# A change to a kernel

A Trainium2 kernel in Tile for eight cores. Each change is traced through the code before it is run; then its result is given, and at the end why.

## The inputs

From the reference program:

~~~python
kernel_name = 'mk_xattn_seq_d1_seqx_r4_1e631f'
~~~

The reference program's inputs, by name, type and shape, before any split over the cores:

~~~text
x: bfloat16 [32, 256, 256]
ctx_768: bfloat16 [32, 256, 192]
L0_xattn_ln1_g: bfloat16 [256]
L0_xattn_ln1_b: bfloat16 [256]
L0_xattn_ln2_g: bfloat16 [256]
L0_xattn_ln2_b: bfloat16 [256]
L0_xattn_ln3_g: bfloat16 [256]
L0_xattn_ln3_b: bfloat16 [256]
L0_xattn_sa_wq: bfloat16 [256, 1024]
L0_xattn_sa_wk: bfloat16 [256, 1024]
L0_xattn_sa_wv: bfloat16 [256, 1024]
L0_xattn_sa_wo: bfloat16 [1024, 256]
L0_xattn_sa_bo: bfloat16 [256]
L0_xattn_ca_wq: bfloat16 [256, 1024]
L0_xattn_ca_wk: bfloat16 [192, 1024]
L0_xattn_ca_wv: bfloat16 [192, 1024]
L0_xattn_ca_wo: bfloat16 [1024, 256]
L0_xattn_ca_bo: bfloat16 [256]
L0_xattn_ff_w1: bfloat16 [256, 2048]
L0_xattn_ff_b1: bfloat16 [2048]
L0_xattn_ff_w2: bfloat16 [1024, 256]
L0_xattn_ff_b2: bfloat16 [256]
~~~

## The kernel

This version passes the check below.

~~~python
import concourse.bass as bass
import concourse.tile as tile
from concourse import mybir
from concourse.masks import make_identity
BF = mybir.dt.bfloat16
F32 = mybir.dt.float32
ACTF = mybir.ActivationFunctionType
OP = mybir.AluOpType
AX = mybir.AxisListType
NB = 4
P = 128
GROUPS = [list(range(8))]
def input_shard_spec():
    s = (("core_a", "core_b", "hbm"), None, None)
    return {"x": s, "ctx_768": s}
def kernel(tc, ins, outs):
    nc = tc.nc
    I = {k.replace("L0_xattn_", ""): v for k, v in ins.items()}
    out = outs[0]
    V, A, T, G = nc.vector, nc.scalar, nc.tensor, nc.gpsimd
    out_v = out[:, :, :].rearrange("(r b) (p i) d -> b p r (i d)", b=NB, i=2)
    from contextlib import ExitStack
    with ExitStack() as es:
        const = es.enter_context(tc.sbuf_pool(name="const", bufs=1))
        work = es.enter_context(tc.sbuf_pool(name="work", bufs=2))
        ptp = es.enter_context(tc.sbuf_pool(name="ptp", bufs=4))
        ps_s = es.enter_context(tc.psum_pool(name="ps_s", bufs=2))
        ps_o = es.enter_context(tc.psum_pool(name="ps_o", bufs=2))
        ps_m = es.enter_context(tc.psum_pool(name="ps_m", bufs=2))
        xin = [const.tile([P, 2, 256], BF, name=f"xin{b}") for b in range(NB)]
        cin = [const.tile([P, 2, 192], BF, name=f"cin{b}") for b in range(NB)]
        def load_x(b):
            nc.sync.dma_start(out=xin[b][:], in_=I["x"][b].rearrange("(p i) d -> p i d", i=2))
        def load_c(b):
            nc.sync.dma_start(out=cin[b][:], in_=I["ctx_768"][b].rearrange("(p i) d -> p i d", i=2))
        def wload(name, kp, eng):
            w = I[name]
            K, N = w.shape
            t = const.tile([kp, K // kp, N], BF, name="w_" + name)
            eng.dma_start(out=t[:], in_=w[:, :].rearrange("(k p) n -> p k n", p=kp))
            return t
        load_x(0)
        vec = const.tile([28, P], BF, name="vec")
        for n, nm in enumerate(["ln1_g", "ln1_b", "ln2_g", "ln2_b", "ln3_g", "ln3_b"]):
            A.dma_start(out=vec[2 * n : 2 * n + 2, :], in_=I[nm][:].rearrange("(k p) -> k p", p=P))
        A.dma_start(out=vec[12:28, :], in_=I["ff_b1"][:].rearrange("(k p) -> k p", p=P))
        wq = wload("sa_wq", P, nc.sync)
        wk = wload("sa_wk", P, A)
        wv = wload("sa_wv", P, nc.sync)
        load_c(0)
        load_x(1)
        bob = {}
        for nm in ("sa_bo", "ca_bo", "ff_b2"):
            t = const.tile([P, 256], BF, name="b_" + nm)
            nc.sync.dma_start(out=t[:], in_=I[nm][:].partition_broadcast(P))
            bob[nm] = t
        wo = wload("sa_wo", P, nc.sync)
        cwk = wload("ca_wk", 96, A)
        cwv = wload("ca_wv", 96, nc.sync)
        cwq = wload("ca_wq", P, A)
        cwo = wload("ca_wo", P, nc.sync)
        w1 = wload("ff_w1", P, A)
        w2 = wload("ff_w2", P, nc.sync)
        for b in range(1, NB):
            load_c(b)
            if b > 1:
                load_x(b)
        ident = const.tile([P, P], BF, name="ident")
        make_identity(nc, ident[:])
        cols = const.tile([P, 28], F32, name="cols")
        pv = ps_m.tile([P, 28], BF, name="pm")
        T.transpose(pv[:], vec[:], ident[:28, :28])
        V.tensor_copy(cols[:], pv[:])
        mhalf = const.tile([P, 2], F32, name="mhalf")
        G.memset(mhalf[:], -0.5)
        vaug = {}
        for w in ("s", "c"):
            for n in range(2):
                t = const.tile([P, 2, 16, 65], BF, name=f"vaug{w}{n}")
                G.memset(t[:, :, :, 64:65], 1.0)
                vaug[w, n] = t
        rz = const.tile([P, 2, NB, 2, 16], F32, name="rz")
        def layernorm_T(x, gi, tag):
            st = work.tile([P, 2, 6], F32, name="st")
            mv = work.tile([P, 2, 2], F32, name="mv")
            for i in range(2):
                V.bn_stats(st[:, i, :], x[:, i, :])
                V.bn_aggr(mv[:, i, :], st[:, i, :])
            rs = work.tile([P, 2], F32, name="rs")
            G.tensor_scalar_add(rs[:], mv[:, :, 1], 1e-5)
            G.tensor_tensor(rs[:], rs[:], mhalf[:], op=OP.pow)
            xn = work.tile([P, 2, 256], BF, name="xn")
            for i in range(2):
                V.tensor_scalar(xn[:, i, :], x[:, i, :], mv[:, i, 0:1], rs[:, i : i + 1], op0=OP.subtract, op1=OP.mult)
            pt = ps_m.tile([P, 2, 256], BF, name="pm")
            for k in range(2):
                for i in range(2):
                    T.transpose(pt[:, k, i * P : (i + 1) * P], xn[:, i, k * P : (k + 1) * P], ident[:])
            hT = work.tile([P, 2, 256], BF, name="hT" + tag)
            for k in range(2):
                V.tensor_scalar(hT[:, k, :], pt[:, k, :], cols[:, gi + k : gi + k + 1], cols[:, gi + 2 + k : gi + 3 + k], op0=OP.mult, op1=OP.add)
            return hT
        def proj_T(w, hT, name, kp, evac):
            t = work.tile([P, 8, 256], BF, name=name)
            for m2 in range(4):
                ps = ps_m.tile([P, 2, 256], F32, name="pm")
                for j in range(2):
                    m = 2 * m2 + j
                    for k in range(2):
                        T.matmul(ps[:, j, :], lhsT=w[:, k, m * P : (m + 1) * P], rhs=hT[:kp, k, :], start=k == 0, stop=k == 1)
                evac(t[:, 2 * m2 : 2 * m2 + 2, :], ps[:])
            return t
        def proj_V(w, hT, t, kp, evac):
            for i in range(2):
                for n in range(2):
                    ps = ps_m.tile([P, 8, 64], F32, name="pm")
                    for k in range(2):
                        T.matmul(ps[:].rearrange("p a b -> p (a b)"), lhsT=hT[:kp, k, i * P : (i + 1) * P], rhs=w[:, k, n * 512 : (n + 1) * 512], start=k == 0, stop=k == 1)
                    evac(t[:, i, n * 8 : (n + 1) * 8, 0:64], ps[:])
        def dve(o, i):
            V.tensor_copy(o, i)
        def act(o, i):
            A.copy(o, i)
        def attention(a, b, qT, kT, va):
            osb = work.tile([P, 2, 1024], BF, name="osb")
            oT = work.tile([P, 8, 256], BF, name="oT")
            for g in range(4):
                po = [ps_o.tile([P, 4, 65], F32, name="po") for _ in range(2)]
                for mm in range(2):
                    m = 2 * g + mm
                    ps = ps_s.tile([P, 2, 2, 256], F32, name="ps")
                    for jt in range(2):
                        for h in range(2):
                            T.matmul(ps[:, h, jt, :], lhsT=kT[h * 64 : h * 64 + 64, m, jt * P : (jt + 1) * P], rhs=qT[h * 64 : h * 64 + 64, m, :], start=True, stop=True)
                    pT = ptp.tile([P, 2, 2, 256], BF, name="pT")
                    A.activation(pT[:], ps[:], ACTF.Exp, scale=0.125)
                    for i in range(2):
                        for h in range(2):
                            for jt in range(2):
                                T.matmul(po[i][:, 2 * mm + h, :], lhsT=pT[:, h, jt, i * P : (i + 1) * P], rhs=va[:, jt, 2 * m + h, :], start=jt == 0, stop=jt == 1)
                for i in range(2):
                    r = rz[:, a, b, i, 4 * g : 4 * g + 4]
                    V.reciprocal(r, po[i][:, :, 64])
                    V.tensor_tensor(osb[:, i, g * 256 : (g + 1) * 256].rearrange("p (h d) -> p h d", d=64), po[i][:, :, 0:64], r.unsqueeze(2).to_broadcast([P, 4, 64]), op=OP.mult)
                if g % 2 == 1:
                    hf = g // 2
                    pt = ps_m.tile([P, 4, 256], BF, name="pm")
                    for m4 in range(4):
                        for i in range(2):
                            T.transpose(pt[:, m4, i * P : (i + 1) * P], osb[:, i, (hf * 4 + m4) * P : (hf * 4 + m4 + 1) * P], ident[:])
                    V.tensor_copy(oT[:, hf * 4 : hf * 4 + 4, :], pt[:])
            return oT
        def out_proj(aT, w, res, name, dt):
            ps = ps_m.tile([P, 2, 256], F32, name="pm")
            for i in range(2):
                for m in range(8):
                    T.matmul(ps[:, i, :], lhsT=aT[:, m, i * P : (i + 1) * P], rhs=w[:, m, :], start=m == 0, stop=m == 7)
            y = work.tile([P, 2, 256], dt, name=name)
            V.tensor_tensor(y[:], ps[:], res[:], op=OP.add)
            return y
        def add_bias(x, bias, name, dt):
            t = work.tile([P, 2, 256], dt, name=name)
            for i in range(2):
                G.tensor_tensor(t[:, i, :], x[:, i, :], bias[:], op=OP.add)
            return t
        every = [const.tile([P, 8, 512], BF, name=f"every{b}") for b in range(NB)]
        for b in range(NB):
            x0 = xin[b]
            hT = layernorm_T(x0, 0, "1")
            xb = add_bias(x0, bob["sa_bo"], "xb0", F32)
            qT = proj_T(wq, hT, "qT", P, dve)
            kT = proj_T(wk, hT, "kT", P, act)
            va = vaug["s", b % 2]
            proj_V(wv, hT, va, P, act)
            oT = attention(0, b, qT, kT, va)
            x1 = out_proj(oT, wo, xb, "x1", F32)
            ptc = ps_m.tile([96, 2, 256], BF, name="pm")
            for k in range(2):
                for i in range(2):
                    T.transpose(ptc[:, k, i * P : (i + 1) * P], cin[b][:, i, k * 96 : (k + 1) * 96], ident[:])
            cT = work.tile([96, 2, 256], BF, name="cT")
            V.tensor_copy(cT[:], ptc[:])
            ckT = proj_T(cwk, cT, "ckT", 96, act)
            cva = vaug["c", b % 2]
            proj_V(cwv, cT, cva, 96, act)
            hT = layernorm_T(x1, 4, "2")
            xb = add_bias(x1, bob["ca_bo"], "xb1", F32)
            cqT = proj_T(cwq, hT, "cqT", P, dve)
            oT = attention(1, b, cqT, ckT, cva)
            x2 = out_proj(oT, cwo, xb, "x2", F32)
            hT = layernorm_T(x2, 8, "3")
            xb = add_bias(x2, bob["ff_b2"], "xb2", F32)
            gT = work.tile([P, 8, 256], BF, name="gT")
            for m in range(8):
                pg = ps_m.tile([P, 2, 256], F32, name="pm")
                for j, mm in enumerate((m + 8, m)):
                    for k in range(2):
                        T.matmul(pg[:, j, :], lhsT=w1[:, k, mm * P : (mm + 1) * P], rhs=hT[:, k, :], start=k == 0, stop=k == 1)
                ge = ptp.tile([P, 256], BF, name="ge")
                A.activation(ge[:], pg[:, 0, :], ACTF.Gelu, bias=cols[:, 12 + 8 + m : 13 + 8 + m])
                V.scalar_tensor_tensor(gT[:, m, :], pg[:, 1, :], cols[:, 12 + m : 13 + m], ge[:], op0=OP.add, op1=OP.mult)
            y = out_proj(gT, w2, xb, "y", BF)
            with tc.collective(replica_groups=GROUPS, shared_outs=[every[b][:]], sems=1) as cc:
                (recv,) = cc.sems
                inc = cc.remote_dma_broadcast_einops(every[b][:], y[:].rearrange("p i d -> p (i d)"), remote_sem=recv, repeat="R p f -> S p R f")
                cc.wait_inc(recv, inc, acquire=[every[b][:]])
            nc.sync.dma_start(out=out_v[b], in_=every[b][:])
~~~

## The check

Each version is built for the chip and then run in the instruction-level simulator with its race detector on. The run must end, and the outputs must be finite and agree with the reference within bounds. A version can fail by a data race, a semaphore race, a deadlock, NaN or inf, wrong values, a read of memory that it has not written, or a refusal by the build. The simulator fills memory that was never written with NaN and refuses most reads of bytes that still belong to an earlier tile. Tile gives a tile its slot at its first write; tiles of one tag take their slots in the order in which the code first writes them, while other ready work may be reordered; a deadlock over slots is found when the kernel is built.

## Change 1, to the kernel above

~~~diff
--- before.py
+++ after.py
@@ -6,7 +6,7 @@
 F32 = mybir.dt.float32
 ACTF = mybir.ActivationFunctionType
 OP = mybir.AluOpType
-AX = mybir.AxisListType
+ET = mybir.EngineType
 NB = 4
 P = 128
 GROUPS = [list(range(8))]
@@ -27,64 +27,75 @@
         ps_s = es.enter_context(tc.psum_pool(name="ps_s", bufs=2))
         ps_o = es.enter_context(tc.psum_pool(name="ps_o", bufs=2))
         ps_m = es.enter_context(tc.psum_pool(name="ps_m", bufs=2))
-        xin = [const.tile([P, 2, 256], BF, name=f"xin{b}") for b in range(NB)]
-        cin = [const.tile([P, 2, 192], BF, name=f"cin{b}") for b in range(NB)]
-        def load_x(b):
-            nc.sync.dma_start(out=xin[b][:], in_=I["x"][b].rearrange("(p i) d -> p i d", i=2))
-        def load_c(b):
-            nc.sync.dma_start(out=cin[b][:], in_=I["ctx_768"][b].rearrange("(p i) d -> p i d", i=2))
+        xin = const.tile([P, NB, 2, 256], BF, name="xin")
+        cin = const.tile([P, NB, 2, 192], BF, name="cin")
+        x_v = I["x"][:, :, :].rearrange("b (p i) d -> p b (i d)", i=2)
+        c_v = I["ctx_768"][:, :, :].rearrange("b (p i) d -> p b (i d)", i=2)
+        def load_x(a, z):
+            nc.sync.dma_start(out=xin[:, a:z].rearrange("p b i d -> p b (i d)"), in_=x_v[:, a:z])
         def wload(name, kp, eng):
             w = I[name]
             K, N = w.shape
             t = const.tile([kp, K // kp, N], BF, name="w_" + name)
             eng.dma_start(out=t[:], in_=w[:, :].rearrange("(k p) n -> p k n", p=kp))
             return t
-        load_x(0)
-        vec = const.tile([28, P], BF, name="vec")
-        for n, nm in enumerate(["ln1_g", "ln1_b", "ln2_g", "ln2_b", "ln3_g", "ln3_b"]):
-            A.dma_start(out=vec[2 * n : 2 * n + 2, :], in_=I[nm][:].rearrange("(k p) -> k p", p=P))
-        A.dma_start(out=vec[12:28, :], in_=I["ff_b1"][:].rearrange("(k p) -> k p", p=P))
+        vec1 = const.tile([4, P], BF, name="vec1")
+        vec2 = const.tile([24, P], BF, name="vec2")
+        def load_vec(dst, nm):
+            A.dma_start(out=dst, in_=I[nm][:].rearrange("(k p) -> k p", p=P))
+        load_x(0, 1)
+        load_vec(vec1[0:2, :], "ln1_g")
         wq = wload("sa_wq", P, nc.sync)
-        wk = wload("sa_wk", P, A)
+        load_vec(vec1[2:4, :], "ln1_b")
+        wk = wload("sa_wk", P, nc.sync)
         wv = wload("sa_wv", P, nc.sync)
-        load_c(0)
-        load_x(1)
+        load_x(1, 4)
+        nc.sync.dma_start(out=cin[:].rearrange("p b i d -> p b (i d)"), in_=c_v)
         bob = {}
-        for nm in ("sa_bo", "ca_bo", "ff_b2"):
+        def load_bias(nm):
             t = const.tile([P, 256], BF, name="b_" + nm)
-            nc.sync.dma_start(out=t[:], in_=I[nm][:].partition_broadcast(P))
+            A.dma_start(out=t[:], in_=I[nm][:].partition_broadcast(P))
             bob[nm] = t
+        load_bias("sa_bo")
+        cwk = wload("ca_wk", 96, nc.sync)
+        cwv = wload("ca_wv", 96, nc.sync)
         wo = wload("sa_wo", P, nc.sync)
-        cwk = wload("ca_wk", 96, A)
-        cwv = wload("ca_wv", 96, nc.sync)
-        cwq = wload("ca_wq", P, A)
+        load_vec(vec2[0:2, :], "ln2_g")
+        load_vec(vec2[2:4, :], "ln2_b")
+        cwq = wload("ca_wq", P, nc.sync)
+        load_bias("ca_bo")
         cwo = wload("ca_wo", P, nc.sync)
-        w1 = wload("ff_w1", P, A)
+        load_vec(vec2[4:6, :], "ln3_g")
+        load_vec(vec2[6:8, :], "ln3_b")
+        load_vec(vec2[8:24, :], "ff_b1")
+        load_bias("ff_b2")
+        w1 = wload("ff_w1", P, nc.sync)
         w2 = wload("ff_w2", P, nc.sync)
-        for b in range(1, NB):
-            load_c(b)
-            if b > 1:
-                load_x(b)
         ident = const.tile([P, P], BF, name="ident")
         make_identity(nc, ident[:])
-        cols = const.tile([P, 28], F32, name="cols")
-        pv = ps_m.tile([P, 28], BF, name="pm")
-        T.transpose(pv[:], vec[:], ident[:28, :28])
-        V.tensor_copy(cols[:], pv[:])
         mhalf = const.tile([P, 2], F32, name="mhalf")
         G.memset(mhalf[:], -0.5)
+        cols1 = const.tile([P, 4], F32, name="cols1")
+        cols2 = const.tile([P, 24], F32, name="cols2")
         vaug = {}
         for w in ("s", "c"):
             for n in range(2):
                 t = const.tile([P, 2, 16, 65], BF, name=f"vaug{w}{n}")
                 G.memset(t[:, :, :, 64:65], 1.0)
                 vaug[w, n] = t
-        rz = const.tile([P, 2, NB, 2, 16], F32, name="rz")
-        def layernorm_T(x, gi, tag):
+        rz = const.tile([P, 2, NB, 4, 2, 4], F32, name="rz")
+        every = [const.tile([P, 8, 512], BF, name=f"every{b}") for b in range(NB)]
+        S = [dict() for _ in range(NB)]
+        def vec_cols(dst, src, n):
+            pv = ps_m.tile([P, 24], BF, name="pm")
+            T.transpose(pv[:, :n], src[:], ident[:n, :n])
+            V.tensor_copy(dst[:], pv[:, :n])
+        def ln_stats(x):
             st = work.tile([P, 2, 6], F32, name="st")
             mv = work.tile([P, 2, 2], F32, name="mv")
             for i in range(2):
                 V.bn_stats(st[:, i, :], x[:, i, :])
+            for i in range(2):
                 V.bn_aggr(mv[:, i, :], st[:, i, :])
             rs = work.tile([P, 2], F32, name="rs")
             G.tensor_scalar_add(rs[:], mv[:, :, 1], 1e-5)
@@ -92,116 +103,219 @@
             xn = work.tile([P, 2, 256], BF, name="xn")
             for i in range(2):
                 V.tensor_scalar(xn[:, i, :], x[:, i, :], mv[:, i, 0:1], rs[:, i : i + 1], op0=OP.subtract, op1=OP.mult)
+            return xn
+        def ln_T(xn, c, gi, tag):
             pt = ps_m.tile([P, 2, 256], BF, name="pm")
             for k in range(2):
                 for i in range(2):
                     T.transpose(pt[:, k, i * P : (i + 1) * P], xn[:, i, k * P : (k + 1) * P], ident[:])
             hT = work.tile([P, 2, 256], BF, name="hT" + tag)
             for k in range(2):
-                V.tensor_scalar(hT[:, k, :], pt[:, k, :], cols[:, gi + k : gi + k + 1], cols[:, gi + 2 + k : gi + 3 + k], op0=OP.mult, op1=OP.add)
+                V.tensor_scalar(hT[:, k, :], pt[:, k, :], c[:, gi + k : gi + k + 1], c[:, gi + 2 + k : gi + 3 + k], op0=OP.mult, op1=OP.add)
             return hT
-        def proj_T(w, hT, name, kp, evac):
-            t = work.tile([P, 8, 256], BF, name=name)
-            for m2 in range(4):
+        def evac(eng, o, i):
+            if eng == "a":
+                A.copy(o, i)
+            else:
+                V.tensor_copy(o, i)
+        def add_bias(x, bias, name):
+            t = work.tile([P, 2, 256], F32, name=name)
+            for i in range(2):
+                G.tensor_tensor(t[:, i, :], x[:, i, :], bias[:], op=OP.add)
+            return t
+        def c_projT(b, key, src, w, kp, c, eng):
+            def f():
+                hT = S[b][src]
                 ps = ps_m.tile([P, 2, 256], F32, name="pm")
                 for j in range(2):
-                    m = 2 * m2 + j
+                    m = 2 * c + j
                     for k in range(2):
                         T.matmul(ps[:, j, :], lhsT=w[:, k, m * P : (m + 1) * P], rhs=hT[:kp, k, :], start=k == 0, stop=k == 1)
-                evac(t[:, 2 * m2 : 2 * m2 + 2, :], ps[:])
-            return t
-        def proj_V(w, hT, t, kp, evac):
-            for i in range(2):
-                for n in range(2):
-                    ps = ps_m.tile([P, 8, 64], F32, name="pm")
-                    for k in range(2):
-                        T.matmul(ps[:].rearrange("p a b -> p (a b)"), lhsT=hT[:kp, k, i * P : (i + 1) * P], rhs=w[:, k, n * 512 : (n + 1) * 512], start=k == 0, stop=k == 1)
-                    evac(t[:, i, n * 8 : (n + 1) * 8, 0:64], ps[:])
-        def dve(o, i):
-            V.tensor_copy(o, i)
-        def act(o, i):
-            A.copy(o, i)
-        def attention(a, b, qT, kT, va):
-            osb = work.tile([P, 2, 1024], BF, name="osb")
-            oT = work.tile([P, 8, 256], BF, name="oT")
-            for g in range(4):
-                po = [ps_o.tile([P, 4, 65], F32, name="po") for _ in range(2)]
-                for mm in range(2):
-                    m = 2 * g + mm
-                    ps = ps_s.tile([P, 2, 2, 256], F32, name="ps")
-                    for jt in range(2):
-                        for h in range(2):
-                            T.matmul(ps[:, h, jt, :], lhsT=kT[h * 64 : h * 64 + 64, m, jt * P : (jt + 1) * P], rhs=qT[h * 64 : h * 64 + 64, m, :], start=True, stop=True)
-                    pT = ptp.tile([P, 2, 2, 256], BF, name="pT")
-                    A.activation(pT[:], ps[:], ACTF.Exp, scale=0.125)
+                t = work.tile([P, 2, 256], BF, name=f"{key}{c}")
+                evac(eng, t[:], ps[:])
+                S[b][key, c] = t
+            return (2, f)
+        def c_projV(b, a, src, w, kp, i, n, eng):
+            def f():
+                hT = S[b][src]
+                t = vaug[a, b % 2]
+                ps = ps_m.tile([P, 8, 64], F32, name="pm")
+                for k in range(2):
+                    T.matmul(ps[:].rearrange("p a b -> p (a b)"), lhsT=hT[:kp, k, i * P : (i + 1) * P], rhs=w[:, k, n * 512 : (n + 1) * 512], start=k == 0, stop=k == 1)
+                evac(eng, t[:, i, n * 8 : (n + 1) * 8, 0:64], ps[:])
+            return (2, f)
+        def c_ln1(b):
+            def f():
+                x = xin[:, b]
+                S[b]["xn1"] = ln_stats(x)
+                S[b]["xb0"] = add_bias(x, bob["sa_bo"], "xb0")
+            return (0, f)
+        def c_lnT(b, src, dst, c, gi):
+            def f():
+                S[b][dst] = ln_T(S[b][src], c, gi, dst)
+            return (1.2, f)
+        def c_ctxT(b):
+            def f():
+                ptc = ps_m.tile([96, 2, 256], BF, name="pm")
+                for k in range(2):
                     for i in range(2):
-                        for h in range(2):
-                            for jt in range(2):
-                                T.matmul(po[i][:, 2 * mm + h, :], lhsT=pT[:, h, jt, i * P : (i + 1) * P], rhs=va[:, jt, 2 * m + h, :], start=jt == 0, stop=jt == 1)
-                for i in range(2):
-                    r = rz[:, a, b, i, 4 * g : 4 * g + 4]
-                    V.reciprocal(r, po[i][:, :, 64])
-                    V.tensor_tensor(osb[:, i, g * 256 : (g + 1) * 256].rearrange("p (h d) -> p h d", d=64), po[i][:, :, 0:64], r.unsqueeze(2).to_broadcast([P, 4, 64]), op=OP.mult)
-                if g % 2 == 1:
-                    hf = g // 2
-                    pt = ps_m.tile([P, 4, 256], BF, name="pm")
-                    for m4 in range(4):
-                        for i in range(2):
-                            T.transpose(pt[:, m4, i * P : (i + 1) * P], osb[:, i, (hf * 4 + m4) * P : (hf * 4 + m4 + 1) * P], ident[:])
-                    V.tensor_copy(oT[:, hf * 4 : hf * 4 + 4, :], pt[:])
-            return oT
-        def out_proj(aT, w, res, name, dt):
+                        T.transpose(ptc[:, k, i * P : (i + 1) * P], cin[:, b, i, k * 96 : (k + 1) * 96], ident[:])
+                cT = work.tile([96, 2, 256], BF, name="cT")
+                V.tensor_copy(cT[:], ptc[:])
+                S[b]["cT"] = cT
+            return (1.2, f)
+        def c_oT(a, b, g):
+            def f():
+                osb = S[b]["osb", a, g]
+                pt = ps_m.tile([P, 2, 256], BF, name="pm")
+                for m in range(2):
+                    for i in range(2):
+                        T.transpose(pt[:, m, i * P : (i + 1) * P], osb[:, i, m * P : (m + 1) * P], ident[:])
+                t = work.tile([P, 2, 256], BF, name=f"oT{g}")
+                V.tensor_copy(t[:], pt[:])
+                S[b]["oT", a, g] = t
+            return (1.0, f)
+        def mm_out(b, lhs, w, res, name, dt):
             ps = ps_m.tile([P, 2, 256], F32, name="pm")
             for i in range(2):
                 for m in range(8):
-                    T.matmul(ps[:, i, :], lhsT=aT[:, m, i * P : (i + 1) * P], rhs=w[:, m, :], start=m == 0, stop=m == 7)
+                    T.matmul(ps[:, i, :], lhsT=lhs(m)[:, i * P : (i + 1) * P], rhs=w[:, m, :], start=m == 0, stop=m == 7)
             y = work.tile([P, 2, 256], dt, name=name)
-            V.tensor_tensor(y[:], ps[:], res[:], op=OP.add)
+            V.tensor_tensor(y[:], ps[:], S[b][res][:], op=OP.add)
             return y
-        def add_bias(x, bias, name, dt):
-            t = work.tile([P, 2, 256], dt, name=name)
-            for i in range(2):
-                G.tensor_tensor(t[:, i, :], x[:, i, :], bias[:], op=OP.add)
-            return t
-        every = [const.tile([P, 8, 512], BF, name=f"every{b}") for b in range(NB)]
-        for b in range(NB):
-            x0 = xin[b]
-            hT = layernorm_T(x0, 0, "1")
-            xb = add_bias(x0, bob["sa_bo"], "xb0", F32)
-            qT = proj_T(wq, hT, "qT", P, dve)
-            kT = proj_T(wk, hT, "kT", P, act)
-            va = vaug["s", b % 2]
-            proj_V(wv, hT, va, P, act)
-            oT = attention(0, b, qT, kT, va)
-            x1 = out_proj(oT, wo, xb, "x1", F32)
-            ptc = ps_m.tile([96, 2, 256], BF, name="pm")
-            for k in range(2):
-                for i in range(2):
-                    T.transpose(ptc[:, k, i * P : (i + 1) * P], cin[b][:, i, k * 96 : (k + 1) * 96], ident[:])
-            cT = work.tile([96, 2, 256], BF, name="cT")
-            V.tensor_copy(cT[:], ptc[:])
-            ckT = proj_T(cwk, cT, "ckT", 96, act)
-            cva = vaug["c", b % 2]
-            proj_V(cwv, cT, cva, 96, act)
-            hT = layernorm_T(x1, 4, "2")
-            xb = add_bias(x1, bob["ca_bo"], "xb1", F32)
-            cqT = proj_T(cwq, hT, "cqT", P, dve)
-            oT = attention(1, b, cqT, ckT, cva)
-            x2 = out_proj(oT, cwo, xb, "x2", F32)
-            hT = layernorm_T(x2, 8, "3")
-            xb = add_bias(x2, bob["ff_b2"], "xb2", F32)
-            gT = work.tile([P, 8, 256], BF, name="gT")
-            for m in range(8):
+        def c_oproj(a, b):
+            def f():
+                w, bias, res, xo, xbn = ((wo, "ca_bo", "xb0", "xn2", "xb1"), (cwo, "ff_b2", "xb1", "xn3", "xb2"))[a]
+                x1 = mm_out(b, lambda m: S[b]["oT", a, m // 2][:, m % 2, :], w, res, f"x{a + 1}", F32)
+                S[b][xo] = ln_stats(x1)
+                S[b][xbn] = add_bias(x1, bob[bias], xbn)
+            return (8, f)
+        def c_ff1(b, m):
+            def f():
+                if m == 0:
+                    S[b]["gT"] = [work.tile([P, 256], BF, name=f"gT{q}") for q in range(8)]
+                hT = S[b]["hT3"]
                 pg = ps_m.tile([P, 2, 256], F32, name="pm")
                 for j, mm in enumerate((m + 8, m)):
                     for k in range(2):
                         T.matmul(pg[:, j, :], lhsT=w1[:, k, mm * P : (mm + 1) * P], rhs=hT[:, k, :], start=k == 0, stop=k == 1)
                 ge = ptp.tile([P, 256], BF, name="ge")
-                A.activation(ge[:], pg[:, 0, :], ACTF.Gelu, bias=cols[:, 12 + 8 + m : 13 + 8 + m])
-                V.scalar_tensor_tensor(gT[:, m, :], pg[:, 1, :], cols[:, 12 + m : 13 + m], ge[:], op0=OP.add, op1=OP.mult)
-            y = out_proj(gT, w2, xb, "y", BF)
-            with tc.collective(replica_groups=GROUPS, shared_outs=[every[b][:]], sems=1) as cc:
-                (recv,) = cc.sems
-                inc = cc.remote_dma_broadcast_einops(every[b][:], y[:].rearrange("p i d -> p (i d)"), remote_sem=recv, repeat="R p f -> S p R f")
-                cc.wait_inc(recv, inc, acquire=[every[b][:]])
-            nc.sync.dma_start(out=out_v[b], in_=every[b][:])
+                A.activation(ge[:], pg[:, 0, :], ACTF.Gelu, bias=cols2[:, 8 + 8 + m : 9 + 8 + m])
+                V.scalar_tensor_tensor(S[b]["gT"][m][:], pg[:, 1, :], cols2[:, 8 + m : 9 + m], ge[:], op0=OP.add, op1=OP.mult)
+            return (2, f)
+        def c_ff2(b):
+            def f():
+                y = mm_out(b, lambda m: S[b]["gT"][m], w2, "xb2", "y", BF)
+                with tc.collective(replica_groups=GROUPS, shared_outs=[every[b][:]], sems=1) as cc:
+                    (recv,) = cc.sems
+                    inc = cc.remote_dma_broadcast_einops(every[b][:], y[:].rearrange("p i d -> p (i d)"), remote_sem=recv, repeat="R p f -> S p R f")
+                    cc.wait_inc(recv, inc, acquire=[every[b][:]])
+                nc.sync.dma_start(out=out_v[b], in_=every[b][:])
+            return (8, f)
+        def scores(a, b, g):
+            q, k = (("q", "k"), ("cq", "ck"))[a]
+            qT, kT = S[b][q, g], S[b][k, g]
+            pTs = []
+            pss = []
+            for mm in range(2):
+                ps = ps_s.tile([P, 2, 2, 256], F32, name="ps")
+                for jt in range(2):
+                    for h in range(2):
+                        T.matmul(ps[:, h, jt, :], lhsT=kT[h * 64 : h * 64 + 64, mm, jt * P : (jt + 1) * P], rhs=qT[h * 64 : h * 64 + 64, mm, :], start=True, stop=True)
+                pss.append(ps)
+            for mm in range(2):
+                pT = ptp.tile([P, 2, 2, 256], BF, name="pT")
+                A.activation(pT[:], pss[mm][:], ACTF.Exp, scale=0.125)
+                pTs.append(pT)
+            return pTs
+        def av(a, b, g, pTs):
+            va = vaug["sc"[a], b % 2]
+            osb = work.tile([P, 2, 256], BF, name="osb")
+            for i in range(2):
+                po = ps_o.tile([P, 4, 65], F32, name="po")
+                for mm in range(2):
+                    for h in range(2):
+                        for jt in range(2):
+                            T.matmul(po[:, 2 * mm + h, :], lhsT=pTs[mm][:, h, jt, i * P : (i + 1) * P], rhs=va[:, jt, 4 * g + 2 * mm + h, :], start=jt == 0, stop=jt == 1)
+                r = rz[:, a, b, g, i, :]
+                V.reciprocal(r, po[:, :, 64])
+                V.tensor_tensor(osb[:, i, :].rearrange("p (h d) -> p h d", d=64), po[:, :, 0:64], r.unsqueeze(2).to_broadcast([P, 4, 64]), op=OP.mult)
+            S[b]["osb", a, g] = osb
+        def qk(b, c):
+            return [c_projT(b, "q", "hT1", wq, P, c, "v"), c_projT(b, "k", "hT1", wk, P, c, "a")]
+        def vv(b, n):
+            return [c_projV(b, "s", "hT1", wv, P, i, n, "a") for i in range(2)]
+        def ckv(b):
+            r = [c_ctxT(b)]
+            for c in range(4):
+                r.append(c_projT(b, "ck", "cT", cwk, 96, c, "av"[c % 2]))
+            for n in range(2):
+                r += [c_projV(b, "c", "cT", cwv, 96, i, n, "a") for i in range(2)]
+            return r
+        def cq(b, c0, c1):
+            r = [c_projT(b, "cq", "hT2", cwq, P, c, "av"[c % 2]) for c in range(c0, c1)]
+            return ([c_lnT(b, "xn2", "hT2", cols2, 0)] if c0 == 0 else []) + r
+        def qkv(b):
+            return [c_lnT(b, "xn1", "hT1", cols1, 0)] + qk(b, 0) + qk(b, 1) + vv(b, 0) + vv(b, 1) + qk(b, 2) + qk(b, 3)
+        def ff1(b):
+            return [c_lnT(b, "xn3", "hT3", cols2, 4)] + [c_ff1(b, m) for m in range(8)]
+        def run(l):
+            for _, f in l:
+                f()
+        phases = [(0, 0), (0, 1), (1, 0), (0, 2), (1, 1), (0, 3), (1, 2), (1, 3)]
+        fills = [
+            vv(0, 0) + qk(0, 1) + vv(0, 1) + [c_ln1(1)] + qk(0, 2) + qk(0, 3) + qkv(1)[:9] + [c_ln1(2)],
+            [c_oproj(0, 0)] + qkv(1)[9:] + ckv(0) + cq(0, 0, 4),
+            [c_oproj(0, 1)] + qkv(2) + [c_ln1(3)],
+            [c_oproj(1, 0)] + ckv(1) + cq(1, 0, 4),
+            [c_oproj(0, 2)] + qkv(3) + ckv(2)[:5],
+            [c_oproj(1, 1)] + ckv(2)[5:] + cq(2, 0, 4) + ckv(3)[:5],
+            [c_oproj(0, 3)] + ckv(3)[5:] + cq(3, 0, 4) + [c_lnT(0, "xn3", "hT3", cols2, 4), c_lnT(1, "xn3", "hT3x", cols2, 4)],
+            [c_oproj(1, 2), c_ff2(0), c_ff2(1)],
+        ]
+        with tc.manual_schedule(engines={ET.PE, ET.Activation}):
+            vec_cols(cols1, vec1, 4)
+            c_ln1(0)[1]()
+            run([c_lnT(0, "xn1", "hT1", cols1, 0)])
+            run(qk(0, 0))
+            pend = None
+            first2 = True
+            for pi, (a, b) in enumerate(phases):
+                fill = list(fills[pi])
+                for g in range(4):
+                    pT = scores(a, b, g)
+                    if pend is not None:
+                        pa, pb, pg, ppT = pend
+                        av(pa, pb, pg, ppT)
+                        t = c_oT(pa, pb, pg)
+                        pos = 0
+                        if g == 0:
+                            fill.insert(0, t)
+                        else:
+                            fill.insert(min(1, len(fill)), t)
+                        if pi == 7 and g == 0:
+                            fill.pop(0)
+                            S[1]["hT3"] = S[1].get("hT3x")
+                            run([c_ff1(0, m) for m in range(4)])
+                            t[1]()
+                            run([c_ff1(0, m) for m in range(4, 8)] + [c_ff1(1, m) for m in range(8)])
+                    pend = (a, b, g, pT)
+                    if first2:
+                        first2 = False
+                        vec_cols(cols2, vec2, 24)
+                    budget = sum(c for c, _ in fill) / (4 - g)
+                    done = 0
+                    while fill and (g == 3 or done < budget - 0.5):
+                        c, f = fill.pop(0)
+                        f()
+                        done += c
+            pa, pb, pg, ppT = pend
+            av(pa, pb, pg, ppT)
+            run([c_lnT(2, "xn3", "hT3", cols2, 4)])
+            run([c_oT(pa, pb, pg)])
+            run([c_oproj(1, 3)])
+            run([c_ff1(2, m) for m in range(8)])
+            run([c_lnT(3, "xn3", "hT3", cols2, 4)])
+            run([c_ff2(2)])
+            run([c_ff1(3, m) for m in range(8)])
+            run([c_ff2(3)])
~~~

### Trace

**1. The diff, hunk by hunk.**
- `AX` goes, `ET` comes.
- `xin` and `cin` become single tiles. `vec` splits into `vec1` and `vec2`, and `cols` into `cols1` and `cols2`. DMA issue order changes.
- `rz` gains a group dimension, `every` moves up and `S` holds tiles by key.
- `layernorm_T` splits into `ln_stats`, which writes tags `st`, `mv`, `rs`, `xn`, and `ln_T`, which reads `xn` on PE.
- Projections write per-chunk tags `q0..q3`, `k*`, `cq*`, `ck*`. `oT0..3` and `gT0..7` are split likewise, and `osb` is per group.
- Attention becomes `scores` and `av`, with work interleaved from `fills`.
- All runs under `tc.manual_schedule(engines={ET.PE, ET.Activation})`.

**2. Vector columns.** `vec1` rows 0:2 are ln1_g and 2:4 ln1_b; `ln_T(..., cols1, 0)` reads 0,1 and 2,3. `vec2` holds ln2 at 0..3, ln3 at 4..7 and ff_b1 at 8..23. The calls use gi 0 and 4, and the GELU bias reads `8 + 8 + m`, whose last column is 23. `vec_cols(cols2, vec2, 24)` is traced in phase 0, before any use. The indices agree.

**3. Space.**
- PSUM: `ps` is 4096 bytes, two banks, times 2 makes 4. `po` adds 2 and `pm` adds 2, eight in all.
- SBUF per partition: weights 45056, `every` 32768, `vaug` 16640, `xin` and `cin` 7168, other constants about 3.5 KB.
- Work: projection chunks 16·1024·2 = 32768, `oT` 8192, `gT` 8192, residuals and x1/x2 20480, the rest about 16 KB. `ptp` takes 10240.
- The total is near 201000 bytes, against 212992 usable by the Trainium skill's SBUF page. It fits with over 11000 to spare.

**4. Are chunks ready for `scores` in phase 0?** The fill costs 4+4+4+0+4+4+17.2+0 = 37.2, so the g=0 budget is 9.3. It runs vv(0,0), qk(0,1) and one vv(0,1) piece, giving 10. At g=1 `S[0]["q",1]` exists. g=1 then runs the inserted oT, the other vv piece, `c_ln1(1)`, qk(0,2) and q3, giving 9, which is not below about 8.9. At g=2 chunk 2 exists; g=2 adds k3 before g=3. `qkv(1)[:9]` covers lnT, chunks 0 and 1 and both V halves. In phase 1, chunk 2 of batch 1 follows `c_oproj(0,0)` and is complete by the end of g=1. No key is missing.

**5. Is `vaug` overwritten early?** `vaug["s",0]` is rewritten by `qkv(2)` in phase 2; its last reader, av(0,0,3), is traced at phase 1 g=0. `vaug["c",0]` is rewritten in phase 5; av(1,0,3) was traced at phase 3 g=0. The ones column 64 is never touched, since the evacuation writes `0:64`. Those orders hold.

**6. Chunk tags with two slots.** `q*` of batch 2 is written in phase 2, after batch 0's phase 0 readers. `ck*` of batch 3 is written in phase 5, and batch 1 was read in phase 4. `xb0` of batch 2 waits for `c_oproj(0,0)` in fill 1, but nothing on PE before that needs it. `xb2` of batch 2 waits for `c_ff2(0)`, the very next fill, and PE reaches it without needing that tile. `gT*` of batches 0 and 1 take both slots, then batch 2 waits for `c_ff2(0)`, already traced. These tags drain.

**7. The shared tag `xn`.** Every `ln_stats` makes `work.tile([P, 2, 256], BF, name="xn")` in `work`, with `bufs=2`. Previously transposes followed at once. Now the tile lives until its `c_lnT`. Can three be alive? Numbering the first writes:
- #0: ln1(0), read before the phases.
- #1: ln1(1), read in fill 0 by `qkv(1)[:9]`.
- #2: ln1(2), read in fill 2 by `qkv(2)`.
- #3: oproj(0,0), read in fill 1 by `cq(0)`.
- #4: oproj(0,1) in fill 2, read in fill 3 by `cq(1)`.
- #5: ln1(3) at the end of fill 2, read in fill 4 by `qkv(3)`.
- #6: oproj(1,0) in fill 3, stored as `xn3` of batch 0.
- #7: oproj(0,2) in fill 4, read in fill 5 by `cq(2)`.
- #8: oproj(1,1) in fill 5, stored as `xn3` of batch 1.
- #9: oproj(0,3) in fill 6, stored as `xn2` of batch 3, read by `cq(3)`.

**8. Middle cases.** In fill 3, #4 and #5 hold both slots when #6 wants one. The #6 write is on Vector, and PE continues through `ckv(1)` to the transposes of #4, which do not need #6. The slot frees. Fill 4 (#7 behind #5) and fill 5 (#8 behind #7) pass in the same way: the releasing reader does not depend on the waiting tile. A temporary third tile is therefore no deadlock by itself.

**9. Fill 6.** Its order is:
`[c_oproj(0, 3)] + ckv(3)[5:] + cq(3, 0, 4) + [c_lnT(0, "xn3", ...), c_lnT(1, "xn3", ...)]`.
On entry #6 and #8 are both unread. Their only readers are the two final `c_lnT` entries. The write of #9 in `c_oproj(0,3)` finds both slots held. The first entry of `cq(3,0,4)` is `c_lnT(b, "xn2", "hT2", ...)`, whose `T.transpose(..., xn[:, i, ...], ident[:])` needs #9. On PE, those transposes stand before the transposes of #6 and #8.

**10. Can reordering save it?** The block names `ET.PE` as manually scheduled, so PE keeps the traced order: `fill.pop(0)` yields entries in list order, and the oT insertion at index 0 or 1 does not exchange these. The scheduler may move Vector work, but the #9 write needs a slot, a slot needs the PE read of #6 or #8, and that read sits behind PE's read of #9. Free-pool or rotating slots make no difference, as both are occupied. The phase 3 and 5 products have no other reader: phase 7 uses `hT3` and `hT3x`, made by those same late calls.

**11. Remaining places.** `hT3` and `hT3x` have separate tags. The collective uses the same form with `y` at two slots. In the tail, `c_lnT(2)` reads `xn3` from `c_oproj(1,2)`, and `c_oproj(1,3)` comes before `c_lnT(3)`. The `x_v` and `c_v` DMAs keep partition first on the SBUF side. No earlier fault appears there.

**12. Weighing.** The circle on `xn` in phase 6 is independent of timing: it follows from the fixed PE order and `bufs=2`. Operands, spaces and keys gave nothing that would stop the trace before scheduling. The forecast is a slot deadlock, found while the kernel is built.

Verdict before the run: it deadlocks (chance of passing: 4 in 100).

### Result

The version deadlocked.

~~~text
concourse.bass_interp.DeadlockException: Deadlock detected!
Tile xn_2126 (needed by I-2127, InstTensorScalarPtr from kernel.py::105) is waiting for a slot of tag 'xn' (without tag= or offset=, a tile's tag is its name) of pool 'work' (bufs=2); all of that tag's slots are held by xn_1207, xn_1829.
If the tiles on a line above must be live at the same time, raise bufs= for their tag or give some of them another tag.
Core 0, ins I-2237, InstMatmult from kernel.py::111 deadlocked waiting for instruction I-2127, InstTensorScalarPtr from kernel.py::105 to complete in instruction I-2237
Core 0, ins I-2238, InstMatmult from kernel.py::111 deadlocked waiting for instruction I-2128, InstTensorScalarPtr from kernel.py::105 to complete in instruction I-2238
Core 0, ins I-2238, InstMatmult from kernel.py::111 deadlocked waiting for instruction I-2237, InstMatmult from kernel.py::111 to start in instruction I-2238
Core 0, ins I-2239, InstMatmult from kernel.py::111 deadlocked waiting for instruction I-2238, InstMatmult from kernel.py::111 to start in instruction I-2239
Core 0, ins I-2240, InstMatmult from kernel.py::111 deadlocked waiting for instructi
~~~

## Trying a fix

Steps 9 and 10 found this fault: `xn_2126` is likely #9, holders `xn_1207` and `xn_1829` likely #6 and #8, with I-2237 being PE's blocked transpose. The cut message adds nothing needed. A repair can let `xn3` tiles wait without occupying the slots of `xn2`.

~~~diff
--- before.py
+++ after.py
@@ -91,5 +91,5 @@
             T.transpose(pv[:, :n], src[:], ident[:n, :n])
             V.tensor_copy(dst[:], pv[:, :n])
-        def ln_stats(x):
+        def ln_stats(x, name):
             st = work.tile([P, 2, 6], F32, name="st")
             mv = work.tile([P, 2, 2], F32, name="mv")
@@ -101,5 +101,5 @@
             G.tensor_scalar_add(rs[:], mv[:, :, 1], 1e-5)
             G.tensor_tensor(rs[:], rs[:], mhalf[:], op=OP.pow)
-            xn = work.tile([P, 2, 256], BF, name="xn")
+            xn = work.tile([P, 2, 256], BF, name=name)
             for i in range(2):
                 V.tensor_scalar(xn[:, i, :], x[:, i, :], mv[:, i, 0:1], rs[:, i : i + 1], op0=OP.subtract, op1=OP.mult)
@@ -148,5 +148,5 @@
             def f():
                 x = xin[:, b]
-                S[b]["xn1"] = ln_stats(x)
+                S[b]["xn1"] = ln_stats(x, "xn1")
                 S[b]["xb0"] = add_bias(x, bob["sa_bo"], "xb0")
             return (0, f)
@@ -188,5 +188,5 @@
                 w, bias, res, xo, xbn = ((wo, "ca_bo", "xb0", "xn2", "xb1"), (cwo, "ff_b2", "xb1", "xn3", "xb2"))[a]
                 x1 = mm_out(b, lambda m: S[b]["oT", a, m // 2][:, m % 2, :], w, res, f"x{a + 1}", F32)
-                S[b][xo] = ln_stats(x1)
+                S[b][xo] = ln_stats(x1, xo)
                 S[b][xbn] = add_bias(x1, bob[bias], xbn)
             return (8, f)
~~~

Each of `xn1`, `xn2` and `xn3` now has two slots, and in each tag the reader of batch b stands on PE before anything that needs batch b + 2. Four more slots of 1024 bytes take 4096 of the roughly 11000 spare. The other tags drain in PE order, `xb2` of batch 2 included. The remaining risk is a fault at run time in the manual schedule or the collectives, hidden so far by the build's stop. Chance of passing: 88 in 100.

The patched version passed the check.

The pass confirms that separate `xn1`, `xn2` and `xn3` tags remove the circle and that no second fault stops this check; the patched version was not run on a chip. The patch cures the fault for the check, keeps the interleaving and gives up 4096 bytes per partition. Moving `c_lnT(0, "xn3", "hT3", cols2, 4)` ahead of `c_oproj(0, 3)` in fill 6 is another place to mend, untested.

## Why change 1 failed

The deciding rule, from the slot rules under "The check" and the code: two slots cannot serve three tiles when the release of either held slot lies behind an instruction that needs the third tile, in an order that the scheduler may not change. Before the change, the same tag with two slots was safe because `layernorm_T` transposed each `xn` straight after writing it, so no reader stood behind a later tile's reader.

On a chip. The build stops while the instructions are being ordered, so no program exists and nothing reaches a chip.

The trace in hindsight. Step 9 decided it, and step 10 closed the escape through reordering; both hold. A recount of the ten first writes, #0 to #9, agrees. The space sum of step 3 comes out near 201000 to 202000 bytes of about 208 KiB, which leaves room for the added slots. Step 8 rightly let fills 3, 4 and 5 pass, since there the releasing reader comes before any PE read of the waiting tile. The failing build stopped before the places in step 11 could be run; the patched version ran them and passed, so no second fault was hidden there that this check finds.

To carry over. When a fused step is split so that its product is consumed in a later work item under a fixed engine order, number the first writes of each shared tag and check that a slot's last reader stands before anything in that order that needs the tile waiting for the slot.
